# A change to a kernel

A Trainium2 kernel in Tile for eight cores. Each change is traced through the code before it is run; then its result is given, and at the end why.

## The inputs

From the reference program:

~~~python
kernel_name = 'mk_macaron_d1_jaxref_r8_b293f8'
~~~

The reference program's inputs, by name, type and shape, before any split over the cores:

~~~text
L0_attn_x: bfloat16 [2, 2048, 128]
L0_attn_rope_cos: bfloat16 [508, 4]
L0_attn_rope_sin: bfloat16 [508, 4]
L0_attn_wq: bfloat16 [128, 128]
L0_attn_wk: bfloat16 [128, 128]
L0_attn_wv: bfloat16 [128, 128]
L0_attn_wo: bfloat16 [128, 128]
L0_attn_q_norm_w: bfloat16 [8]
L0_attn_k_norm_w: bfloat16 [8]
L0_ffn_gate_w: bfloat16 [8, 128]
L0_ffn_w_gate: bfloat16 [8, 128, 176]
L0_ffn_w_up: bfloat16 [8, 128, 176]
L0_ffn_w_down: bfloat16 [8, 176, 128]
L0_ffn_sw_gate: bfloat16 [128, 176]
L0_ffn_sw_up: bfloat16 [128, 176]
L0_ffn_sw_down: bfloat16 [176, 128]
L0_ffn_shared_gate_w: bfloat16 [1, 128]
~~~

## The kernel

This version passes the check below. Parts that the changes do not touch are left out, as marked.

~~~python
import math
import numpy as np
import ml_dtypes
import concourse.tile as tile
import concourse.bass as bass
from concourse import mybir
A = mybir.ActivationFunctionType
O = mybir.AluOpType
AX = mybir.AxisListType
BF = mybir.dt.bfloat16
F16 = mybir.dt.float16
F32 = mybir.dt.float32
I32 = mybir.dt.int32
GROUPS = [list(range(8))]
NCH = 13
SHIFT = 50.0
BG = 1.8
def input_shard_spec():
    return {}
def _selector():
    s = np.zeros((9, NCH * 128), np.float32)
    for i in range(1584):
        s[i // 176, i] = 1.0
    return s.astype(ml_dtypes.bfloat16)
def _rope_pad():
    t = np.zeros((64, 8), np.float32)
    t[:, 0:4] = 1.0
    return t.astype(ml_dtypes.bfloat16)
class Kern:
    def __init__(self, tc, ins, outs, cp, wp, pp):
        self.tc, self.nc, self.ins, self.out = tc, tc.nc, ins, outs[0]
        self.cp, self.wp, self.pp = cp, wp, pp
    def ps(self, tag, shape, dt, name):
        return self.pp.tile(shape, dt, name=name, tag=tag, bufs=3 if tag == "S" else 1)
    def identity(self):
        nc, cp = self.nc, self.cp
        ones = self.ones = cp.tile([128, 128], F32, name="ones")
        nc.gpsimd.memset(ones[:], 1.0)
        self.mhalf = cp.tile([128, 64], F32, name="mhalf")
        nc.gpsimd.memset(self.mhalf[:], -0.5)
        warm = cp.tile([128, 1], F32, name="warm")
        nc.scalar.activation(warm[:], ones[:, 0:1], A.Silu)
        self.id32 = cp.tile([128, 128], F32, name="id32")
        nc.gpsimd.affine_select(out=self.id32[:], in_=ones[:], compare_op=O.is_equal, fill=0.0, base=0,
                                pattern=[[-1, 128]], channel_multiplier=1)
        self.id16 = cp.tile([128, 128], F16, name="id16")
        nc.gpsimd.tensor_copy(self.id16[:], self.id32[:])
        self.idb = cp.tile([128, 128], BF, name="idb")
        nc.gpsimd.tensor_copy(self.idb[:], self.id32[:])
    def consts(self):
        nc, cp, ins = self.nc, self.cp, self.ins
# ... lines 52 to 54 left out
        warm = self.pewarm = cp.tile([128, 512], BF, name="pe_warm")
        nc.vector.memset(warm[:], 0.0)
        pw = self.ps("S", [128, 2, 512], F32, "pe_warm_out")
        for _ in range(16):
            nc.tensor.matmul(pw[:, 0, :], warm[:, 0:128], warm[:], start=True, stop=True)
        pid = nc.sync.partition_id()
        for h in range(2):
            xb = cp.tile([128, 2, 128], BF, name=f"xb{h}")
# ... lines 63 to 67 left out
        gw = self.gw = cp.tile([9, 128], BF, name="gw")
        nc.scalar.dma_start(out=gw[0:8, :], in_=ins["L0_ffn_gate_w"][:, :])
        nc.scalar.dma_start(out=gw[8:9, :], in_=ins["L0_ffn_shared_gate_w"][:, :])
        self.wg = cp.tile([128, NCH * 128], BF, name="wg")
        self.wu = cp.tile([128, NCH * 128], BF, name="wu")
# ... lines 73 to 76 left out
        self.sel = cp.tile([128, NCH * 128], BF, name="sel")
# ... lines 78 to 80 left out
        self.wd = cp.tile([128, NCH, 128], BF, name="wd")
# ... lines 82 to 84 left out
        wraw = self.wraw = cp.tile([128, 4, 128], BF, name="wraw")
        for i, n in enumerate(("wq", "wk", "wv", "wo")):
            (nc.sync if i % 2 else nc.scalar).dma_start(out=wraw[:, i, :], in_=ins["L0_attn_" + n][:, :])
        nw = cp.tile([128, 2, 8], BF, name="nw")
        for i, n in enumerate(("q_norm_w", "k_norm_w")):
            nc.gpsimd.dma_start(out=nw[:, i, :], in_=ins["L0_attn_" + n][:].unsqueeze(0).broadcast_to([128, 8]))
        dram = self.nc.dram_tensor("rope_tab", [512, 8], BF)
# ... lines 92 to 96 left out
        rb = cp.tile([128, 8], BF, name="rb")
        nc.gpsimd.dma_start(out=rb[0:64, :], in_=padt[:, :])
        nc.gpsimd.dma_start(out=rb[64:128, :], in_=dram[bass.ds(pidg * 64, 64), :])
        self.cos = cp.tile([128, 8], F32, name="cos")
        self.sin = cp.tile([128, 8], F32, name="sin")
# ... lines 102 to 107 left out
        self.wqk = cp.tile([128, 2, 16, 8], F32, name="wqk")
        nc.gpsimd.tensor_scalar(self.wqk[:, 0], nw[:, 0:1, :].broadcast_to([128, 16, 8]), 1.0 / math.sqrt(8.0), None, op0=O.mult)
        nc.gpsimd.tensor_copy(self.wqk[:, 1], nw[:, 1:2, :].broadcast_to([128, 16, 8]))
        self.wcos = cp.tile([128, 2, 16, 8], F32, name="wcos")
        self.wsin = cp.tile([128, 2, 16, 8], F32, name="wsin")
# ... lines 113 to 117 left out
        for h in range(2):
            q = cp.tile([128, 2, 4, 4, 32], F16, name=f"qtok{h}")
            k = cp.tile([128, 2, 2, 4, 32], F16, name=f"ktok{h}")
            v = cp.tile([128, 2, 16, 9], F16, name=f"vown{h}")
# ... lines 122 to 128 left out
            self.kown.append(cp.tile([128, 2, 256], F16, name=f"kown{h}"))
            self.kall.append(cp.tile([128, 8, 2, 256], F16, name=f"kall{h}"))
            self.vall.append(cp.tile([128, 8, 2 * 16 * 9], F16, name=f"vall{h}"))
        self.cTs = [cp.tile([128, 256], F16, name=f"cT{i}") for i in range(2)]
        self.qz = [cp.tile([128, 4, 4, 64], F16, name=f"qz{i}") for i in range(2)]
# ... lines 134 to 137 left out
        self.gwT = None
    def prep_gate(self):
        nc, cp, gw = self.nc, self.cp, self.gw
        pt = self.ps("pv", [128, 9], BF, "pt_gw")
        nc.tensor.transpose(pt[:], gw[:], self.idb[0:9, 0:9])
        self.gwT = cp.tile([128, 9], BF, name="gwT")
        nc.vector.tensor_copy(self.gwT[:, 0:8], pt[:, 0:8])
        nc.vector.tensor_scalar(self.gwT[:, 8:9], pt[:, 8:9], 0.5, None, op0=O.mult)
    def prep_weights(self):
        nc, cp, wraw = self.nc, self.cp, self.wraw
        pw = self.ps("pv", [128, 4, 128], BF, "pt_w")
        for i in range(4):
            nc.tensor.transpose(pw[:, i, :], wraw[:, i, :], self.idb[:])
        self.wqkvo = cp.tile([128, 512], BF, name="wqkvo")
        nc.vector.tensor_copy(self.wqkvo[:], pw[:].rearrange("p a b -> p (a b)"))
    def rsqrt(self, x, scale, eps, n, pre, power=False, pool=True):
        nc, wp = self.nc, self.wp
        v = wp.tile([128, n], F32, name=pre + "_rv", tag=f"rs_v{n}", bufs=2)
        nc.vector.tensor_scalar(v[:], x, scale, eps, op0=O.mult, op1=O.add)
        y = wp.tile([128, n], F32, name=pre + "_rs", tag=f"rs_y{n}", bufs=2)
# ... lines 158 to 160 left out
        sh = wp.tile([128, n], I32, name=pre + "_sh", tag=f"rs_sh{n}", bufs=2)
        nc.vector.tensor_scalar(sh[:], v[:].bitcast(I32), 1, None, op0=O.logical_shift_right)
        nc.vector.tensor_scalar(y[:].bitcast(I32), sh[:], -1.0, float(0x5F3759DF), op0=O.mult, op1=O.add)
        t = wp.tile([128, n], F32, name=pre + "_t", tag=f"rs_t{n}", bufs=2)
# ... lines 165 to 172 left out
        for _ in range(2):
# ... lines 174 to 177 left out
    def ln_steps(self, x, pre, split, res):
        nc, wp = self.nc, self.wp
        g = nc.gpsimd
        st = wp.tile([128, 2, 6], F32, name=pre + "_st", tag="ln_st", bufs=2)
        mv = wp.tile([128, 2, 2], F32, name=pre + "_mv", tag="ln_mv", bufs=2)
# ... lines 183 to 189 left out
        hi = wp.tile([128, 2, 128], F16, name=pre + "_hi", tag="ln_hi", bufs=2)
# ... lines 191 to 196 left out
        xn = wp.tile([128, 2, 128], F32, name=pre + "_xn", tag="ln_xn", bufs=2)
# ... lines 198 to 201 left out
        lo = wp.tile([128, 2, 128], F16, name=pre + "_lo", tag="ln_lo", bufs=2)
# ... lines 203 to 205 left out
    def gating(self, lg, pre, bg, tag="m"):
        nc, wp = self.nc, self.wp
        e = nc.gpsimd if bg else nc.vector
        t8 = wp.tile([128, 2, 8], F32, name=pre + "_t8", tag="f_t8", bufs=2)
        for j in range(2):
            nc.vector.max(t8[:, j, :], lg[:, j, 0:8])
        yield 0.2
        nb = wp.tile([128, 2], F32, name=pre + "_nb", tag="f_nb", bufs=2)
        e.tensor_tensor(nb[:], t8[:, :, 0], t8[:, :, 1], op=O.add)
        e.tensor_scalar(nb[:], nb[:], -0.5, None, op0=O.mult)
        e.memset(t8[:, :, 2:8], 3.0e38)
        yield 0.3, 0.8
        rp = wp.tile([128, 2, 8], F32, name=pre + "_rp", tag="f_rp", bufs=2)
        for j in range(2):
            nc.vector.match_replace(rp[:, j, :], t8[:, j, :], lg[:, j, 0:8], -3.0e38)
        mk = wp.tile([128, 2, 9], F32, name=pre + "_mk", tag="f_mk", bufs=2)
        e.memset(mk[:], 1.0)
        nc.vector.tensor_tensor(mk[:, :, 0:8], rp[:], lg[:, :, 0:8], op=O.not_equal)
        th = wp.tile([128, 2, 9], F32, name=pre + "_th", tag="f_th", bufs=2)
        for j in range(2):
            nc.scalar.activation(th[:, j, 0:8], lg[:, j, 0:8], A.Tanh, bias=nb[:, j:j + 1], scale=1.0)
        nc.scalar.activation(th[:, :, 8], lg[:, :, 8], A.Tanh)
        yield 0.4, 1.0
        c = wp.tile([128, 2, 9], F16, name=pre + "_c", tag="f_c", bufs=2)
        nc.vector.scalar_tensor_tensor(c[:], th[:], 1.0, mk[:], op0=O.add, op1=O.mult)
        yield 0.2, 0.4
        pc = self.ps(tag, [9, 256], F16, pre + "_pc")
        for j in range(2):
            nc.tensor.transpose(pc[:, j * 128:(j + 1) * 128], c[:, j, :], self.id16[:])
        self.cT = self.cTs[self.nc_ % 2]
        self.nc_ += 1
        nc.vector.tensor_copy(self.cT[0:9, :], pc[:])
        yield 0.6
    def spread(self, cT, pre):
        nc = self.nc
        d = nc.dram_tensor(pre + "_cd", [9, 256], F16)
        nc.sync.dma_start(out=d[:, :], in_=cT[0:9, :])
        cb = self.cp.tile([128, NCH, 256], F16, name=pre + "_cb")
        for e in range(9):
            a, end = 176 * e, 176 * e + 176
            while a < end:
                n = min(end, (a // 128 + 1) * 128) - a
                nc.sync.dma_start(out=cb[a % 128:a % 128 + n, a // 128, :], in_=d[e:e + 1, :].broadcast_to([n, 256]))
                a += n
        return cb
    def ffn_bg(self, x, y, pre):
        bg = True
        nc, wp = self.nc, self.wp
        res = []
        yield from self.ln_steps(x, pre, True, res)
        hi, lo = res[0]
        pt = self.ps("m", [128, 4, 128], F16, pre + "_pt")
        for j in range(2):
            nc.tensor.transpose(pt[:, j, :], hi[:, j, :], self.id16[:])
        xT = wp.tile([128, 4, 128], F16, name=pre + "_xT", tag="f_xT", bufs=2)
        for j in range(2):
            nc.tensor.transpose(pt[:, 2 + j, :], lo[:, j, :], self.id16[:])
        nc.vector.tensor_copy(xT[:], pt[:])
        xhT = xT[:, 0:2, :].rearrange("p a b -> p (a b)")
        yield 0.6, 0.3
        pl = self.ps("m", [128, 2, 16], F32, pre + "_pl")
        for j in range(2):
            nc.tensor.matmul(pl[:, j, 0:9], xT[:, j, :], self.gwT[:], start=True, stop=False)
            nc.tensor.matmul(pl[:, j, 0:9], xT[:, 2 + j, :], self.gwT[:], start=False, stop=True)
        lg = wp.tile([128, 2, 9], F32, name=pre + "_lg", tag="f_lg", bufs=2)
        nc.vector.tensor_copy(lg[:], pl[:, :, 0:9])
        yield 0.6, 0.2
        yield from self.gating(lg, pre, bg)
        cT = self.cT
        hh = wp.tile([128, NCH, 256], F16, name=pre + "_h", tag="f_h", bufs=2)
        cb = self.spread(cT, pre)
        for c0 in range(0, NCH, 2):
            n = min(2, NCH - c0)
            rows = 128 if n == 2 else 48
            def mm(w, rhs, name):
                if self.tail:
                    p = self.ps("S", [128, 2, 512], F32, f"{pre}_{name}{c0}")[:, 0, :]
                    for i in range(n):
                        cc = c0 + i
                        nc.tensor.matmul(p[0:rows, i * 256:(i + 1) * 256], w[:, cc * 128:cc * 128 + rows], rhs, start=True, stop=True)
                    return p[0:rows, 0:n * 256]
                p = self.ps("m", [128, 512], F32, f"{pre}_{name}{c0}")
                self.cols += 512
                for i in range(n):
                    cc = c0 + i
                    nc.tensor.matmul(p[0:rows, i * 256:(i + 1) * 256], w[:, cc * 128:cc * 128 + rows], rhs, start=True, stop=True)
                return p[0:rows, 0:n * 256]
            def tl(name):
                return wp.tile([128, 512], F16, name=f"{pre}_{name}{c0}", tag="f_" + name, bufs=2)[0:rows, 0:n * 256]
            hv = hh[0:rows, c0:c0 + n, :].rearrange("p a b -> p (a b)")
            sg = tl("sgb")
            G = mm(self.wg, xhT, "g")
            if self.tail:
                nc.scalar.activation(sg, G, A.Silu)
                yield 0
                U = mm(self.wu, xhT, "u")
# ... lines 302 to 305 left out
            def act(th=th, sg=sg, G=G):
                nc.scalar.activation(th, G, A.Tanh, scale=0.5)
                nc.vector.scalar_tensor_tensor(sg, th, 1.0, G, op0=O.add, op1=O.mult)
            self.deferred.append(act)
            yield 9.0, 1.0
            U = mm(self.wu, xhT, "u")
            nc.vector.scalar_tensor_tensor(hv, U, 0.5, sg, op0=O.mult, op1=O.mult)
            yield 9.0
        for c0 in range(0, NCH, 4):
            m = min(4, NCH - c0)
            rows = 128 if m == 4 else 48
            hv = hh[0:rows, c0:c0 + m, :]
            nc.vector.tensor_tensor(hv, hv, cb[0:rows, c0:c0 + m, :], op=O.mult)
            yield 0.3
        po = self.ps("pv" if self.tail else "m", [128, 2, 128], F32, pre + "_po")
        self.hold = True
        for j in range(2):
            for cc in range(NCH):
                rows = 128 if cc < 12 else 48
                nc.tensor.matmul(po[:, j, :], hh[0:rows, cc, j * 128:(j + 1) * 128], self.wd[0:rows, cc, :], start=(cc == 0), stop=(cc == NCH - 1))
                if cc in (6, 12) and (cc, j) != (12, 1):
                    yield 0.6
        nc.vector.scalar_tensor_tensor(y, po[:], 0.25, x[:], op0=O.mult, op1=O.add)
        self.hold = False
        yield 0.4
    def ffn_fg(self, x, y, pre, power=True, late=False):
        nc, wp, V = self.nc, self.wp, self.nc.vector
        st = wp.tile([128, 2, 6], F32, name=pre + "_st", tag="ln_st", bufs=2)
        mv = wp.tile([128, 2, 2], F32, name=pre + "_mv", tag="ln_mv", bufs=2)
# ... lines 335 to 339 left out
        yield
        if self.gwT is None:
            self.prep_gate()
        hi = wp.tile([128, 2, 128], F16, name=pre + "_hi", tag="ln_hi", bufs=2)
        for j in range(2):
            V.tensor_scalar(hi[:, j, :], x[:, j, :], mv[:, j, 0:1], rs[:, j:j + 1], op0=O.subtract, op1=O.mult)
        yield
        pt = self.ps("S" if late else "m", [128, 4, 128], F16, pre + "_pt")
        xT = wp.tile([128, 4, 128], F16, name=pre + "_xT", tag="f_xT", bufs=2)
        for j in range(2):
            nc.tensor.transpose(pt[:, j, :], hi[:, j, :], self.id16[:])
        V.tensor_copy(xT[:, 0:2], pt[:, 0:2])
        xhT = xT[:, 0:2, :].rearrange("p a b -> p (a b)")
        hh = wp.tile([128, NCH, 256], F16, name=pre + "_h", tag="f_h", bufs=2)
        G, S, C = {}, {}, {}
        def span(p):
            n = 2 if p < 6 else 1
            return 2 * p, n, 128 if n == 2 else 48
        def issue(p):
            c0, n, rows = span(p)
            gu = G[p] = self.ps("S", [128, 2, 512], F32, f"{pre}_gu{p}")
            for a, w in ((0, self.wg), (1, self.wu)):
                for i in range(n):
                    cc = c0 + i
                    nc.tensor.matmul(gu[0:rows, a, i * 256:(i + 1) * 256], w[:, cc * 128:cc * 128 + rows], xhT, start=True, stop=True)
            S[p] = wp.tile([128, 512], F16, name=f"{pre}_sg{p}", tag="f_sgl" if late else "f_sg", bufs=7 if late else 4)
            nc.scalar.activation(S[p][0:rows, 0:n * 256], gu[0:rows, 0, 0:n * 256], A.Silu)
        def mult(p):
            c0, n, rows = span(p)
            hv = hh[0:rows, c0:c0 + n, :].rearrange("p a b -> p (a b)")
            V.tensor_tensor(hv, G[p][0:rows, 1, 0:n * 256], S[p][0:rows, 0:n * 256], op=O.mult)
        def spread(c0):
            m = min(4, NCH - c0)
            rows = 128 if m == 4 else 48
            cs = wp.tile([128, 4, 256], F16, name=f"{pre}_cs{c0}", tag="f_cs", bufs=2)
            CB = self.ps("S", [128, 2, 512], F32, f"{pre}_cb{c0}")
            cv = CB[:].rearrange("p a b -> p (a b)")
            for i in range(m):
                cc = c0 + i
                nc.tensor.matmul(cv[0:rows, i * 256:(i + 1) * 256], self.sel[:, cc * 128:cc * 128 + rows], self.cT[:], start=True, stop=True)
            C[c0] = cs[0:rows, 0:m].rearrange("p a b -> p (a b)")
            nc.scalar.copy(C[c0], cv[0:rows, 0:m * 256])
        def weigh(c0):
            m = min(4, NCH - c0)
            rows = 128 if m == 4 else 48
            hv = hh[0:rows, c0:c0 + m, :].rearrange("p a b -> p (a b)")
            V.tensor_tensor(hv, hv, C[c0], op=O.mult)
        def down(c0):
            for j in range(2):
                for cc in range(c0, min(c0 + 4, NCH)):
                    rows = 128 if cc < 12 else 48
                    nc.tensor.matmul(po[j][:, 0:128], hh[0:rows, cc, j * 128:(j + 1) * 128], self.wd[0:rows, cc, :], start=(cc == 0), stop=(cc == NCH - 1))
        def low():
            xn = wp.tile([128, 2, 128], F32, name=pre + "_xn", tag="ln_xn", bufs=2)
            for j in range(2):
                V.tensor_scalar(xn[:, j, :], x[:, j, :], mv[:, j, 0:1], rs[:, j:j + 1], op0=O.subtract, op1=O.mult)
            lo = wp.tile([128, 2, 128], F16, name=pre + "_lo", tag="ln_lo", bufs=2)
            V.tensor_tensor(lo[:], xn[:], hi[:], op=O.subtract)
            return lo
        def logits(lo, pt, tag="m"):
            for j in range(2):
                nc.tensor.transpose(pt[:, 2 + j, :], lo[:, j, :], self.id16[:])
            V.tensor_copy(xT[:, 2:4], pt[:, 2:4])
            pl = self.ps(tag, [128, 2, 16], F32, pre + "_pl")
            for j in range(2):
                nc.tensor.matmul(pl[:, j, 0:9], xT[:, j, :], self.gwT[:], start=True, stop=False)
                nc.tensor.matmul(pl[:, j, 0:9], xT[:, 2 + j, :], self.gwT[:], start=False, stop=True)
            lg = wp.tile([128, 2, 9], F32, name=pre + "_lg", tag="f_lg", bufs=2)
            return lg, pl
        def rest():
            lo = low()
            yield
            pt = self.ps("m", [128, 4, 128], F16, pre + "_pt2")
            for j in range(2):
                nc.tensor.transpose(pt[:, 2 + j, :], lo[:, j, :], self.id16[:])
            V.tensor_copy(xT[:, 2:4], pt[:, 2:4])
            yield 0.6, 0.3
            pl = self.ps("m", [128, 2, 16], F32, pre + "_pl")
            for j in range(2):
                nc.tensor.matmul(pl[:, j, 0:9], xT[:, j, :], self.gwT[:], start=True, stop=False)
                nc.tensor.matmul(pl[:, j, 0:9], xT[:, 2 + j, :], self.gwT[:], start=False, stop=True)
            lg = wp.tile([128, 2, 9], F32, name=pre + "_lg", tag="f_lg", bufs=2)
            V.tensor_copy(lg[:], pl[:, :, 0:9])
            yield 0.6, 0.2
            yield from self.gating(lg, pre, True)
            C["cb"] = self.spread(self.cT, pre)
            yield 0.1, 8.0
        def rest2():
            cb = C["cb"]
            for c0 in range(0, NCH, 4):
                m = min(4, NCH - c0)
                rows = 128 if m == 4 else 48
                hv = hh[0:rows, c0:c0 + m, :]
                V.tensor_tensor(hv, hv, cb[0:rows, c0:c0 + m, :], op=O.mult)
                yield 0.2
            po = self.ps("m", [128, 2, 128], F32, pre + "_po")
            self.hold = True
            for j in range(2):
                for cc in range(NCH):
                    rows = 128 if cc < 12 else 48
                    nc.tensor.matmul(po[:, j, :], hh[0:rows, cc, j * 128:(j + 1) * 128], self.wd[0:rows, cc, :], start=(cc == 0), stop=(cc == NCH - 1))
                    if cc in (6, 12) and (cc, j) != (12, 1):
                        yield 0.6
            V.scalar_tensor_tensor(y[:], po[:], 0.25, x[:], op0=O.mult, op1=O.add)
            self.hold = False
            yield 0.4, 0.3
        yield
        if late:
            self.rest, self.rest2 = rest, rest2
            for p in range(7):
                issue(p)
                c0, n, rows = span(p)
                su = wp.tile([128, 512], F16, name=f"{pre}_su{p}", tag="f_su", bufs=7)[0:rows, 0:n * 256]
                nc.scalar.copy(su, G[p][0:rows, 1, 0:n * 256])
                hv = hh[0:rows, c0:c0 + n, :].rearrange("p a b -> p (a b)")
                nc.gpsimd.tensor_tensor(hv, su, S[p][0:rows, 0:n * 256], op=O.mult)
                yield
            return
        for p in range(3):
            issue(p)
        lo = low()
        mult(0)
        lg, pl = logits(lo, pt)
        mult(1)
        issue(3)
        V.tensor_copy(lg[:], pl[:, :, 0:9])
        yield
        g = self.gating(lg, pre, False)
        next(g)
        mult(2)
        issue(4)
        next(g)
        mult(3)
        issue(5)
        next(g)
        yield
        mult(4)
        next(g)
        run(g)
        spread(0)
        mult(5)
        issue(6)
        yield
        po = [self.ps(t, [128, 512], F32, f"{pre}_po{t}") for t in ("m", "pv")]
        weigh(0)
        spread(4)
        mult(6)
        down(0)
        weigh(4)
        yield
        spread(8)
        down(4)
        spread(12)
        weigh(8)
        down(8)
        weigh(12)
        yield
        down(12)
        for j in range(2):
            V.scalar_tensor_tensor(y[:, j], po[j][:, 0:128], 0.25, x[:, j, :], op0=O.mult, op1=O.add)
        yield
    def qkv(self, x, h, bg):
        nc, wp, e = self.nc, self.wp, self.nc.vector
        pre = f"a{h}"
        if bg:
            res = []
            yield from self.ln_steps(x, pre, False, res)
            hi = res[0][0]
        else:
            st = wp.tile([128, 2, 6], F32, name=pre + "_st", tag="ln_st", bufs=2)
            mv = wp.tile([128, 2, 2], F32, name=pre + "_mv", tag="ln_mv", bufs=2)
# ... lines 511 to 516 left out
            hi = wp.tile([128, 2, 128], F16, name=pre + "_hi", tag="ln_hi", bufs=2)
            for j in range(2):
                e.tensor_scalar(hi[:, j, :], x[:, j, :], mv[:, j, 0:1], rs[:, j:j + 1], op0=O.subtract, op1=O.mult)
        pt = self.ps("m", [128, 2, 128], F16, pre + "_pt")
        for j in range(2):
            nc.tensor.transpose(pt[:, j, :], hi[:, j, :], self.id16[:])
        xT = wp.tile([128, 2, 128], F16, name=pre + "_xT", tag="a_xT", bufs=2)
        nc.vector.tensor_copy(xT[:], pt[:])
        yield 0.6, 0.3
        raw = wp.tile([128, 2, 384], F32, name=pre + "_raw", tag="a_raw", bufs=1)
        sq = wp.tile([128, 2, 256], F32, name=pre + "_sq", tag="a_sq", bufs=1)
        if bg:
            for j in range(2):
                p = self.ps("m", [128, 512], F32, f"{pre}_qkv{j}")
                nc.tensor.matmul(p[:, 0:384], xT[:, j, :], self.wqkvo[:, 0:384], start=True, stop=True)
                nc.vector.tensor_copy(raw[:, j], p[:, 0:384])
                yield 0.8
            nc.gpsimd.tensor_copy(self.vown[h][:, :, :, 0:8], raw[:, :, 256:384].rearrange("p j (h d) -> p j h d", d=8))
            nc.vector.tensor_tensor(sq[:], raw[:, :, 0:256], raw[:, :, 0:256], op=O.mult)
            yield 0.4
        else:
            ps = [self.ps("m", [128, 512], F32, pre + "_qkv0"), self.ps("pv", [128, 512], F32, pre + "_qkv1")]
            for j in range(2):
                nc.tensor.matmul(ps[j][:, 0:384], xT[:, j, :], self.wqkvo[:, 0:384], start=True, stop=True)
            for j in range(2):
                nc.scalar.activation(sq[:, j, :], ps[j][:, 0:256], A.Square)
            for j in range(2):
                nc.scalar.copy(raw[:, j, 0:256], ps[j][:, 0:256])
            for j in range(2):
                nc.scalar.copy(self.vown[h][:, j, :, 0:8], ps[j][:, 256:384].rearrange("p (h d) -> p h d", d=8))
            yield
        v5 = "p (t g s) d -> p t g (s d)"
        ss = wp.tile([128, 2, 2, 16], F32, name=pre + "_ss", tag="a_ss", bufs=2)
        for a in range(2):
            nc.vector.tensor_reduce(ss[:, a], sq[:, :, 128 * a:128 * a + 128].rearrange("p j (h d) -> p j h d", d=8), axis=AX.X, op=O.add)
        rs2 = self.rsqrt(ss[:].rearrange("p a j h -> p (a j h)"), 0.125, 1e-6, 64, pre, False, bg)
        yield 0.6, 2.0
        for a in (1, 0):
            p = f"{pre}{a}"
            rs = rs2[:, 32 * a:32 * a + 32]
            qn = wp.tile([128, 32, 8], F32, name=p + "_qn", tag="a_qn", bufs=2)
            src = raw[:, :, 128 * a:128 * a + 128].rearrange("p j (h d) -> p j h d", d=8)
            e.tensor_tensor(qn[:].rearrange("p (j h) d -> p j h d", j=2), src, rs.rearrange("p (j h) -> p j h", j=2).unsqueeze(3).broadcast_to([128, 2, 16, 8]), op=O.mult)
            t1 = wp.tile([128, 16, 8], F32, name=p + "_t1", tag="a_t1", bufs=2)
            t2 = wp.tile([128, 16, 8], F32, name=p + "_t2", tag="a_t2", bufs=2)
# ... lines 562 to 564 left out
            t1v, t2v = t1[:].rearrange(v5, t=2, g=4), t2[:].rearrange(v5, t=2, g=4)
            if bg:
                yield 0.5
            if a:
                e.tensor_tensor(self.ktok[h][:, 0, :, :, 0:16], t1v, t2v, op=O.add)
                e.tensor_tensor(self.ktok[h][:, 1, :, :, 0:16], qn[:, 16:32].rearrange(v5, t=2, g=4), self.wqk[:, 1].rearrange(v5, t=2, g=4), op=O.mult)
                if bg:
                    yield 0.4, 0.5
                pk = self.ps("m", [128, 2, 256], F16, pre + "_pk")
                for t in range(2):
                    for j in range(2):
                        nc.tensor.transpose(pk[:, t, j * 128:(j + 1) * 128], self.ktok[h][:, j, t].rearrange("p g c -> p (g c)"), self.id16[:])
                nc.vector.tensor_copy(self.kown[h][:], pk[:])
                self.exchange(h)
                yield 0.8
            else:
                w = self.wqk[:, 0].rearrange(v5, t=2, g=4)
                q1 = qn[:, 16:32].rearrange(v5, t=2, g=4)
                for hg in range(4):
                    t, s = divmod(hg, 2)
                    sl = slice(8 * s, 8 * s + 8)
                    e.tensor_tensor(self.qtok[h][:, 0, hg, :, sl], t1v[:, t, :, sl], t2v[:, t, :, sl], op=O.add)
                    (nc.gpsimd if bg else e).tensor_tensor(self.qtok[h][:, 1, hg, :, sl], q1[:, t, :, sl], w[:, t, :, sl], op=O.mult)
                    if not hg and not bg:
                        yield
                yield 0.4, 0.6
    def qT(self, h, hg, name, pool, tag):
        nc = self.nc
        pq = self.ps("m", [128, 256], F16, f"{name}_pq")
        for j in range(2):
            nc.tensor.transpose(pq[:, j * 128:(j + 1) * 128], self.qtok[h][:, j, hg].rearrange("p g c -> p (g c)"), self.id16[:])
        t = pool.tile([128, 256], F16, name=name, tag=tag, bufs=8)
        nc.vector.tensor_copy(t[:], pq[:])
        return t
    def exchange(self, h):
        with self.tc.collective(replica_groups=GROUPS, shared_outs=[self.kall[h][:], self.vall[h][:]], sems=2) as cc:
            sk, sv = cc.sems
            n = cc.remote_dma_broadcast_einops(self.kall[h][:].rearrange("p r t k -> p r (t k)"), self.kown[h][:].rearrange("p t k -> p (t k)"), remote_sem=sk, repeat="R p f -> S p R f")
            m = cc.remote_dma_broadcast_einops(self.vall[h][:], self.vown[h][:].rearrange("p j h d -> p (j h d)"), remote_sem=sv, repeat="R p f -> S p R f")
            cc.wait_inc(sk, n, acquire=[self.kall[h][:]])
            cc.wait_inc(sv, m, acquire=[self.vall[h][:]])
    def max_hg(self, h, hg):
        nc = self.nc
# ... lines 608 to 622 left out
        m8 = self.wp.tile([128, 4, 2], F32, name=f"m8{h}{hg}", tag="m8", bufs=3)
# ... lines 624 to 626 left out
            pm = [self.ps("S", [128, 2, 512], F32, f"pm{h}{hg}{p}")[:, 0, :] for p in range(2)]
            for p in range(2):
                nc.tensor.matmul(pm[p], blk(1, p), self.kall[h][:, :, t, 64:128], start=True, stop=True)
            pn = self.ps("S", [128, 2, 512], F32, f"pn{h}{hg}")[:, 0, 0:384].rearrange("p (a b) -> p a b", a=6)
# ... lines 631 to 638 left out
        for i, k in enumerate((3, 0, 2)):
            for p in range(2):
                nc.tensor.matmul(pn[:, 2 * i + p, :], blk(k, p), ks, start=True, stop=True)
        for p in range(2 if first else 0):
            nc.vector.reduce_max(m8[:, 0, p:p + 1], pm[p], axis=AX.X)
        nc.vector.tensor_reduce(m8[:, 1:4].rearrange("p a b -> p (a b)"), pn, axis=AX.X, op=O.max)
        e = nc.vector if first else nc.gpsimd
        q = self.qtok[h]
        for u in range(2):
            for half in range(2):
                e.tensor_scalar(q[64 * half:64 * half + 64, :, hg, u::2, 16], m8[64 * u:64 * u + 64, 2 - 2 * half:4 - 2 * half, :],
                                -1.0, -SHIFT, op0=O.mult, op1=O.add)
        if not first:
            yield 0.9, 1.0
        self.qt[h, hg] = self.qT(h, hg, f"qT{h}{hg}", self.wp, "qT")
        yield 0.6, 0.3
    def finish_hg(self, h, hg):
        nc, wp = self.nc, self.wp
        t, s = divmod(hg, 2)
        ot = wp.tile([128, 256], F32, name=f"ot{h}{hg}", tag="t_ot", bufs=2)
        nc.vector.tensor_copy(ot[:], self.pv)
        yield 0.35
        pot = self.ps("m", [128, 2, 4, 32], F32, f"pot{h}{hg}")
        for j in range(2):
            nc.tensor.transpose(pot[:, j].rearrange("p g c -> p (g c)"), ot[:, j * 128:(j + 1) * 128], self.id32[:])
        rl = self.rl[:, h, hg]
        nc.vector.reciprocal(rl, pot[:, :, :, 8])
        nc.vector.tensor_tensor(self.at[h][:, :, t, :, s, :], pot[:, :, :, 0:8], rl.unsqueeze(3).broadcast_to([128, 2, 4, 8]), op=O.mult)
        yield 0.5
    def project(self, h):
        nc, wp = self.nc, self.wp
        pa = self.ps("m", [128, 2, 128], F16, f"pa{h}")
        for j in range(2):
            nc.tensor.transpose(pa[:, j, :], self.at[h][:, j].rearrange("p t g s d -> p (t g s d)"), self.id16[:])
        aT = wp.tile([128, 2, 128], F16, name=f"aT{h}", tag="t_aT", bufs=2)
        nc.vector.tensor_copy(aT[:], pa[:])
        yield 0.6, 0.4
        pw = self.ps("m", [128, 2, 128], F32, f"pw{h}")
        for j in range(2):
            nc.tensor.matmul(pw[:, j, :], aT[:, j, :], self.wqkvo[:, 384:512], start=True, stop=True)
        nc.vector.tensor_tensor(self.x2[h][:], pw[:], self.x1[h][:], op=O.add)
        yield 0.6, 0.4
    def scores(self, h, hg, r):
        nc = self.nc
        t = hg // 2
        qT = self.qt[h, hg]
        S = [self.ps("S", [128, 2, 512], F32, f"S{h}{hg}{r}{sp}") for sp in range(2)]
        for j in range(2):
            for g in range(4):
                nc.tensor.matmul(S[g // 2][:, g % 2, j * 256:(j + 1) * 256], self.kall[h][32 * g:32 * g + 32, r, t, j * 128:(j + 1) * 128],
                                 qT[32 * g:32 * g + 32, :], start=True, stop=True, tile_position=(32 * g, 0))
        return S
    def exps(self, h, hg, r, S):
        P = []
        for sp in range(2):
            p = self.wp.tile([128, 2, 512], BF, name=f"P{h}{hg}{r}{sp}", tag="P", bufs=6)
            self.nc.scalar.activation(p[:], S[sp][:], A.Exp)
            P.append(p)
            if not sp:
                self.flush()
        return P
    def busy(self):
        self.nc.tensor.matmul(self.pvb[:, 256:512], self.pewarm[:, 0:128], self.pewarm[:, 0:256], start=False, stop=False, skip_group_check=True)
        self.cols += 256
    def flush(self):
        for f in self.deferred:
            f()
        self.deferred.clear()
    def step(self, bg, force=False):
        self.flush()
        self.force = force
        return next(bg, 9.0)
    def values(self, h, hg, r, P):
        t, s = divmod(hg, 2)
        v = self.vall[h][:, r, :].rearrange("p (j h d) -> p j h d", j=2, d=9)
        for j in range(2):
            for g in range(4):
                self.nc.tensor.matmul(self.pv[32 * g:32 * g + 9, :], v[:, j, 8 * t + 2 * g + s, :], P[g // 2][:, g % 2, j * 256:(j + 1) * 256],
                                      start=(r == 0 and j == 0), stop=(r == 7 and j == 1), tile_position=(0, 32 * g))
    def attention(self, bg):
        seq = [(h, hg, r) for h in range(2) for hg in range(4) for r in range(8)]
        S = self.scores(*seq[0])
        prev = fin = None
        for i, (h, hg, r) in enumerate(seq):
            self.now = i
            left = BG
            late = bool(self.deferred)
            P = self.exps(h, hg, r, S)
            if i + 1 < len(seq):
                n = seq[i + 1]
                while (n[0], n[1]) not in self.qt:
                    self.step(bg, True)
                S = self.scores(*n)
            if fin:
                run(fin)
                self.finished.add(done)
                left -= 0.9
                fin = None
            elif not late:
                left -= self.step(bg)
            if prev is not None:
                self.values(*prev)
                if prev[2] == 7:
                    while self.hold:
                        self.step(bg, True)
                    done = prev[0:2]
                    fin = self.finish_hg(*done)
                    next(fin)
            prev = (h, hg, r, P)
            self.now = i + 0.5
            while left >= 0.6:
                left -= self.step(bg)
            while self.cols < 768:
                self.busy()
            self.cols = 0
        self.values(*prev)
        self.flush()
        while self.hold:
            self.step(bg, True)
        run(self.finish_hg(1, 3))
        self.force = True
    def attention_exact(self, h):
        nc, wp = self.nc, self.wp
        for hg in range(4):
            nc.vector.memset(self.qtok[h][:, :, hg, :, 16], 0.0)
            q0 = self.qT(h, hg, f"qX{h}{hg}", wp, "q0")
            em = wp.tile([128, 2, 2, 4], F32, name=f"em{h}{hg}", tag="em", bufs=2)
            for g in range(4):
                for j in range(2):
                    for p in range(2):
                        pm = self.ps("S", [128, 2, 512], F32, f"em{h}{hg}{g}{j}{p}")
                        for i in range(2):
                            r0 = 4 * p + 2 * i
                            nc.tensor.matmul(pm[:, i, :], q0[32 * g:32 * g + 32, 128 * j:128 * j + 128],
                                             self.kall[h][32 * g:32 * g + 32, r0:r0 + 2, hg // 2, :], start=True, stop=True, tile_position=(32 * g, 0))
                        nc.vector.reduce_max(em[:, p, j, g:g + 1], pm[:].rearrange("p a b -> p (a b)"), axis=AX.X)
            nc.vector.tensor_tensor(em[:, 0], em[:, 0], em[:, 1], op=O.max)
            nc.vector.tensor_scalar(self.qtok[h][:, :, hg, :, 16], em[:, 0], -1.0, None, op0=O.mult)
            self.qt[h, hg] = self.qT(h, hg, f"qE{h}{hg}", self.wp, "qT")
            for r in range(8):
                self.values(h, hg, r, self.exps(h, hg, r, self.scores(h, hg, r)))
            for _ in self.finish_hg(h, hg):
                pass
    def check(self):
        nc, cp = self.nc, self.cp
        rl = self.rl[:].rearrange("p a b c d -> p (a b c d)")
        ok = cp.tile([128, 64], F32, name="ok")
        nc.vector.tensor_scalar(ok[:], rl, 1.0e-36, None, op0=O.is_ge)
        nc.vector.scalar_tensor_tensor(ok[:], rl, 1.0e25, ok[:], op0=O.is_le, op1=O.mult)
        cnt = cp.tile([128, 1], F32, name="okc")
        nc.vector.reduce_sum(cnt[:], ok[:], axis=AX.X)
        pc = self.ps("m", [1, 1], F32, "okp")
        nc.tensor.matmul(pc[:], cnt[:], self.ones[:, 0:1], start=True, stop=True)
        bad = cp.tile([1, 1], I32, name="bad")
        nc.vector.tensor_scalar(bad[:], pc[:], -1.0, 8192.0, op0=O.mult, op1=O.add)
        return nc.values_load(bad[0:1, 0:1], min_val=0, max_val=8192)
    def chain(self, *gens):
        for g in gens:
            yield from g
    def output(self):
        nc = self.nc
        ya = self.cp.tile([128, 8, 512], BF, name="yall")
        with self.tc.collective(replica_groups=GROUPS, shared_outs=[ya[:]], sems=1) as cc:
            (s,) = cc.sems
            n = cc.remote_dma_broadcast_einops(ya[:], self.y[:].rearrange("p h j c -> p (h j c)"), remote_sem=s, repeat="R p f -> S p R f")
            cc.wait_inc(s, n, acquire=[ya[:]])
        yv = ya[:].rearrange("p r (h j c) -> p r h j c", h=2, j=2)
        for h in range(2):
            o = self.out[h]
            (nc.sync, nc.scalar)[h].dma_start(out=o[512:1536].rearrange("(r p) c -> p r c", p=128), in_=yv[:, :, h, 1, :])
            (nc.scalar, nc.sync)[h].dma_start(out=o[0:512].rearrange("(r p) c -> p r c", p=64), in_=yv[0:64, :, h, 0, :])
            nc.gpsimd.dma_start(out=o[1536:2048].rearrange("(r p) c -> p r c", p=64), in_=yv[64:128, :, h, 0, :])
def run(g):
    for _ in g:
        pass
def kernel(tc, ins, outs):
    with tc.sbuf_pool(name="cp", bufs=1) as cp, tc.sbuf_pool(name="wp", bufs=2) as wp, tc.psum_pool(name="pp", bufs=1) as pp:
        k = Kern(tc, ins, outs, cp, wp, pp)
        k.qt, k.nz, k.finished, k.deferred, k.now, k.force, k.cols = {}, 0, set(), [], 0, False, 0
        k.at = [cp.tile([128, 2, 2, 4, 2, 8], F16, name=f"at{h}") for h in range(2)]
        k.x1 = [cp.tile([128, 2, 128], F32, name=f"x1{h}") for h in range(2)]
        k.x2 = [cp.tile([128, 2, 128], F32, name=f"x2{h}") for h in range(2)]
        k.y = cp.tile([128, 2, 2, 128], BF, name="yb")
        k.rl = cp.tile([128, 2, 4, 2, 4], F32, name="rl")
        k.consts()
        E = mybir.EngineType
        def merge(*gens):
            gens, ready, last = list(gens), {g: 0.0 for g in gens}, None
            while gens:
                if k.hold:
                    g = last
                else:
                    able = [g for g in gens if k.force or ready[g] <= k.now]
                    if not able:
                        yield 9.0
                        continue
                    g = able[0]
                c = next(g, None)
                last = g
                gens.remove(g)
                if c is None:
                    continue
                gens.append(g)
                c, d = c if isinstance(c, tuple) else (c, 0.0)
                ready[g] = k.now + d
                yield c
        def batch1(rest):
            yield from rest
            yield from k.rest2()
            yield from k.qkv(k.x1[1], 1, True)
        def maxes(h, hgs):
            for hg in hgs:
                yield from k.max_hg(h, hg)
        def batch0():
            while (0, 3) not in k.finished:
                yield 0.0, 0.5
            yield from k.project(0)
            yield from k.ffn_bg(k.x2[0], k.y[:, 0], "f20")
        def work(rest):
            yield from merge(maxes(0, (1, 2, 3)), batch1(rest))
            yield from merge(maxes(1, range(4)), batch0())
        def adv(g, n=1):
            for _ in range(n):
                next(g, None)
        nc = tc.nc
        with tc.manual_schedule(engines={E.PE, E.Activation, E.DVE}):
            run(k.ffn_fg(k.x0[0], k.x1[0], "f10", False))
            qa = k.qkv(k.x1[0], 0, False)
            fb = k.ffn_fg(k.x0[1], k.x1[1], "f11", True, True)
            adv(qa)
            k.prep_weights()
            for g, n in ((fb, 1), (qa, 1), (fb, 1), (qa, 1), (fb, 1), (qa, 1), (fb, 5), (qa, 1), (fb, 2)):
                adv(g, n)
            adv(qa)
            gm = k.max_hg(0, 0)
            adv(gm)
            ex = wp.tile([128, 1], F32, name="exp_set")
            nc.scalar.activation(ex[:], k.id32[:, 0:1], A.Exp)
            run(qa)
            run(fb)
            rest = k.rest()
            adv(rest)
            run(gm)
            k.pvb = k.ps("pv", [128, 512], F32, "pv")
            nc.vector.memset(k.pvb[:], 0.0)
            k.pv = k.pvb[:, 0:256]
            bg = work(rest)
            k.attention(bg)
            k.tail = True
            run(k.project(1))
            ft = k.ffn_fg(k.x2[1], k.y[:, 1], "f21")
            for _ in range(5):
                adv(ft)
                adv(bg, 2)
            run(bg)
            bad = k.check()
            run(ft)
        with tc.If(bad != 0):
            for h in range(2):
                k.pv = k.ps("pv", [128, 256], F32, f"pvx{h}")[:]
                nc.vector.memset(k.pv, 0.0)
                k.attention_exact(h)
                run(k.project(h))
                run(k.ffn_fg(k.x2[h], k.y[:, h], f"g2{h}"))
        k.output()
~~~

## The check

Each version is built for the chip and then run in the instruction-level simulator with its race detector on. The run must end, and the outputs must be finite and agree with the reference within bounds. A version can fail by a data race, a semaphore race, a deadlock, NaN or inf, wrong values, a read of memory that it has not written, or a refusal by the build. The simulator fills memory that was never written with NaN and refuses most reads of bytes that still belong to an earlier tile. Tile gives a tile its slot at its first write; tiles of one tag take their slots in the order in which the code first writes them, while other ready work may be reordered; a deadlock over slots is found when the kernel is built.

## Change 1, to the kernel above

~~~diff
--- before.py
+++ after.py
@@ -368,17 +368,19 @@
             c0, n, rows = span(p)
             hv = hh[0:rows, c0:c0 + n, :].rearrange("p a b -> p (a b)")
             V.tensor_tensor(hv, G[p][0:rows, 1, 0:n * 256], S[p][0:rows, 0:n * 256], op=O.mult)
-        def spread(c0):
+        def spread(c0, copy=True):
             m = min(4, NCH - c0)
             rows = 128 if m == 4 else 48
-            cs = wp.tile([128, 4, 256], F16, name=f"{pre}_cs{c0}", tag="f_cs", bufs=2)
             CB = self.ps("S", [128, 2, 512], F32, f"{pre}_cb{c0}")
             cv = CB[:].rearrange("p a b -> p (a b)")
             for i in range(m):
                 cc = c0 + i
                 nc.tensor.matmul(cv[0:rows, i * 256:(i + 1) * 256], self.sel[:, cc * 128:cc * 128 + rows], self.cT[:], start=True, stop=True)
-            C[c0] = cs[0:rows, 0:m].rearrange("p a b -> p (a b)")
-            nc.scalar.copy(C[c0], cv[0:rows, 0:m * 256])
+            C[c0] = cv[0:rows, 0:m * 256]
+            if copy:
+                cs = wp.tile([128, 4, 256], F16, name=f"{pre}_cs{c0}", tag="f_cs", bufs=2)
+                C[c0] = cs[0:rows, 0:m].rearrange("p a b -> p (a b)")
+                nc.scalar.copy(C[c0], cv[0:rows, 0:m * 256])
         def weigh(c0):
             m = min(4, NCH - c0)
             rows = 128 if m == 4 else 48
@@ -396,16 +398,6 @@
             lo = wp.tile([128, 2, 128], F16, name=pre + "_lo", tag="ln_lo", bufs=2)
             V.tensor_tensor(lo[:], xn[:], hi[:], op=O.subtract)
             return lo
-        def logits(lo, pt, tag="m"):
-            for j in range(2):
-                nc.tensor.transpose(pt[:, 2 + j, :], lo[:, j, :], self.id16[:])
-            V.tensor_copy(xT[:, 2:4], pt[:, 2:4])
-            pl = self.ps(tag, [128, 2, 16], F32, pre + "_pl")
-            for j in range(2):
-                nc.tensor.matmul(pl[:, j, 0:9], xT[:, j, :], self.gwT[:], start=True, stop=False)
-                nc.tensor.matmul(pl[:, j, 0:9], xT[:, 2 + j, :], self.gwT[:], start=False, stop=True)
-            lg = wp.tile([128, 2, 9], F32, name=pre + "_lg", tag="f_lg", bufs=2)
-            return lg, pl
         def rest():
             lo = low()
             yield
@@ -455,45 +447,52 @@
                 nc.gpsimd.tensor_tensor(hv, su, S[p][0:rows, 0:n * 256], op=O.mult)
                 yield
             return
-        for p in range(3):
-            issue(p)
+        issue(0)
+        issue(1)
         lo = low()
+        for j in range(2):
+            nc.tensor.transpose(pt[:, 2 + j, :], lo[:, j, :], self.id16[:])
+        issue(2)
+        V.tensor_copy(xT[:, 2:4], pt[:, 2:4])
         mult(0)
-        lg, pl = logits(lo, pt)
-        mult(1)
+        pl = self.ps("m", [128, 2, 16], F32, pre + "_pl")
+        for j in range(2):
+            nc.tensor.matmul(pl[:, j, 0:9], xT[:, j, :], self.gwT[:], start=True, stop=False)
+            nc.tensor.matmul(pl[:, j, 0:9], xT[:, 2 + j, :], self.gwT[:], start=False, stop=True)
+        lg = wp.tile([128, 2, 9], F32, name=pre + "_lg", tag="f_lg", bufs=2)
         issue(3)
         V.tensor_copy(lg[:], pl[:, :, 0:9])
         yield
         g = self.gating(lg, pre, False)
         next(g)
-        mult(2)
+        next(g)
+        mult(1)
         issue(4)
         next(g)
+        mult(2)
+        issue(5)
+        yield
+        next(g)
         mult(3)
-        issue(5)
-        next(g)
-        yield
+        issue(6)
+        run(g)
         mult(4)
-        next(g)
-        run(g)
-        spread(0)
+        po = [self.ps(t, [128, 512], F32, f"{pre}_po{t}") for t in ("m", "pv")]
+        spread(0, False)
         mult(5)
-        issue(6)
-        yield
-        po = [self.ps(t, [128, 512], F32, f"{pre}_po{t}") for t in ("m", "pv")]
-        weigh(0)
         spread(4)
         mult(6)
-        down(0)
-        weigh(4)
         yield
         spread(8)
+        weigh(0)
+        down(0)
+        spread(12, False)
+        weigh(4)
         down(4)
-        spread(12)
+        yield
         weigh(8)
         down(8)
         weigh(12)
-        yield
         down(12)
         for j in range(2):
             V.scalar_tensor_tensor(y[:, j], po[j][:, 0:128], 0.25, x[:, j, :], op0=O.mult, op1=O.add)
@@ -755,7 +754,6 @@
         self.flush()
         while self.hold:
             self.step(bg, True)
-        run(self.finish_hg(1, 3))
         self.force = True
     def attention_exact(self, h):
         nc, wp = self.nc, self.wp
@@ -787,27 +785,38 @@
         nc.vector.scalar_tensor_tensor(ok[:], rl, 1.0e25, ok[:], op0=O.is_le, op1=O.mult)
         cnt = cp.tile([128, 1], F32, name="okc")
         nc.vector.reduce_sum(cnt[:], ok[:], axis=AX.X)
-        pc = self.ps("m", [1, 1], F32, "okp")
-        nc.tensor.matmul(pc[:], cnt[:], self.ones[:, 0:1], start=True, stop=True)
-        bad = cp.tile([1, 1], I32, name="bad")
-        nc.vector.tensor_scalar(bad[:], pc[:], -1.0, 8192.0, op0=O.mult, op1=O.add)
-        return nc.values_load(bad[0:1, 0:1], min_val=0, max_val=8192)
+        all_ = cp.tile([128, 8], F32, name="okall")
+        with self.tc.collective(replica_groups=GROUPS, shared_outs=[all_[:]], sems=1) as cc:
+            (s,) = cc.sems
+            n = cc.remote_dma_broadcast_einops(all_[:].rearrange("p (r f) -> p r f", r=8), cnt[:], remote_sem=s, repeat="R p f -> S p R f")
+            cc.wait_inc(s, n, acquire=[all_[:]])
+        yield
+        tot = cp.tile([128, 1], F32, name="oktot")
+        nc.vector.reduce_sum(tot[:], all_[:], axis=AX.X)
+        pc = self.ps("S", [128, 2, 512], F32, "okp")[0:1, 0, 0:1]
+        nc.tensor.matmul(pc, tot[:], self.ones[:, 0:1], start=True, stop=True)
+        self.bad = cp.tile([1, 1], I32, name="bad")
+        nc.vector.tensor_scalar(self.bad[:], pc, -1.0, 65536.0, op0=O.mult, op1=O.add)
+        yield
+    def warm(self, n):
+        for _ in range(n):
+            self.nc.tensor.matmul(self.pw[:, 0, 0:256], self.pewarm[:, 0:128], self.pewarm[:, 0:256], start=True, stop=True)
     def chain(self, *gens):
         for g in gens:
             yield from g
-    def output(self):
+    def output(self, h, name=""):
         nc = self.nc
-        ya = self.cp.tile([128, 8, 512], BF, name="yall")
+        ya = self.cp.tile([128, 8, 256], BF, name=f"yall{h}{name}")
         with self.tc.collective(replica_groups=GROUPS, shared_outs=[ya[:]], sems=1) as cc:
             (s,) = cc.sems
-            n = cc.remote_dma_broadcast_einops(ya[:], self.y[:].rearrange("p h j c -> p (h j c)"), remote_sem=s, repeat="R p f -> S p R f")
+            n = cc.remote_dma_broadcast_einops(ya[:], self.y[:, h].rearrange("p j c -> p (j c)"), remote_sem=s, repeat="R p f -> S p R f")
             cc.wait_inc(s, n, acquire=[ya[:]])
-        yv = ya[:].rearrange("p r (h j c) -> p r h j c", h=2, j=2)
-        for h in range(2):
-            o = self.out[h]
-            (nc.sync, nc.scalar)[h].dma_start(out=o[512:1536].rearrange("(r p) c -> p r c", p=128), in_=yv[:, :, h, 1, :])
-            (nc.scalar, nc.sync)[h].dma_start(out=o[0:512].rearrange("(r p) c -> p r c", p=64), in_=yv[0:64, :, h, 0, :])
-            nc.gpsimd.dma_start(out=o[1536:2048].rearrange("(r p) c -> p r c", p=64), in_=yv[64:128, :, h, 0, :])
+        yv = ya[:].rearrange("p r (j c) -> p r j c", j=2)
+        o = self.out[h]
+        e = (nc.sync, nc.scalar, nc.gpsimd) if h else (nc.sync, nc.sync, nc.sync)
+        e[0].dma_start(out=o[512:1536].rearrange("(r p) c -> p r c", p=128), in_=yv[:, :, 1, :])
+        e[1].dma_start(out=o[0:512].rearrange("(r p) c -> p r c", p=64), in_=yv[0:64, :, 0, :])
+        e[2].dma_start(out=o[1536:2048].rearrange("(r p) c -> p r c", p=64), in_=yv[64:128, :, 0, :])
 def run(g):
     for _ in g:
         pass
@@ -854,6 +863,8 @@
                 yield 0.0, 0.5
             yield from k.project(0)
             yield from k.ffn_bg(k.x2[0], k.y[:, 0], "f20")
+            k.output(0)
+            yield 0.1
         def work(rest):
             yield from merge(maxes(0, (1, 2, 3)), batch1(rest))
             yield from merge(maxes(1, range(4)), batch0())
@@ -885,14 +896,21 @@
             bg = work(rest)
             k.attention(bg)
             k.tail = True
-            run(k.project(1))
+            k.pw = k.ps("S", [128, 2, 512], F32, "pe_warm_tail")
+            k.warm(4)
+            fin, pr = k.finish_hg(1, 3), k.project(1)
             ft = k.ffn_fg(k.x2[1], k.y[:, 1], "f21")
-            for _ in range(5):
-                adv(ft)
-                adv(bg, 2)
+            ck = k.check()
+            for g, n in ((fin, 4), (fin, 4), (pr, 3), (pr, 6), (ft, 0), (ck, 12), (ft, 0)):
+                adv(g)
+                k.warm(n)
             run(bg)
-            bad = k.check()
+            adv(ft)
+            adv(ft)
+            adv(ft)
+            adv(ck)
             run(ft)
+        bad = nc.values_load(k.bad[0:1, 0:1], min_val=0, max_val=65536)
         with tc.If(bad != 0):
             for h in range(2):
                 k.pv = k.ps("pv", [128, 256], F32, f"pvx{h}")[:]
@@ -900,4 +918,5 @@
                 k.attention_exact(h)
                 run(k.project(h))
                 run(k.ffn_fg(k.x2[h], k.y[:, h], f"g2{h}"))
-        k.output()
+            k.output(0, "x")
+        k.output(1)
~~~

### Trace

1. Hunks in diff order.
   - `spread(c0, copy=True)`: tag "S" tile `CB`. The `f_cs` tile and `nc.scalar.copy` now run only when `copy` is set; otherwise `C[c0]` is the PSUM view.
   - `logits` is removed and its body is inlined with tags "m" and `f_lg`.
   - The `ffn_fg` body reorders `issue`, `mult`, `spread`, `weigh`, `down`, the gating steps and the yields.
   - `attention`: `run(self.finish_hg(1, 3))` is removed.
   - `check`: now a generator with a collective into `okall` [128,8], a `yield`, then "S" tile `okp`, `self.bad`, and constant 65536.
   - `warm(n)`: matmuls into `self.pw`.
   - `output(h, name)`: one half each, `yall` [128,8,256].
   - `batch0`: `k.output(0)`.
   - Main tail: `pe_warm_tail` in "S", interleaved `fin`, `pr`, `ft`, `ck`; `values_load` after the manual block; outputs 0 (again in the If) and 1.

2. `spread` without a copy. `weigh` runs `V.tensor_tensor(hv, hv, C[c0], op=O.mult)` with `hv` in SBUF and `C[0]` in PSUM fp32. The Trainium skill's PSUM page allows one PSUM tensor input to a VectorE instruction, and there is exactly one. For c0=0, `cv[0:128, 0:1024]` matches `hv` at 4×256. For c0=12, m=1 and rows=48, `cv[0:48, 0:256]` matches. Legal.

3. Inlined logits. The removed block wrote `pt[:, 2+j]`, copied to `xT[:, 2:4]`, then made `pl` and `lg`. All of these lines exist again before `V.tensor_copy(lg[:], pl[:, :, 0:9])`. Tag "m" has one slot: `pt` is last read by the `xT[:, 2:4]` copy, which precedes the first write of `pl`. `pl` is read before gating's `pc`, and `pc` is copied inside `run(g)` before `po` is made. Gating stops at five yields; the calls are next, next, next, next, then `run`, which makes `pc`. Every piece has its producer.

4. Slots of tag "S" in `ffn_fg` alone. `bufs=3 if tag == "S"`, and each slot is 2×512 fp32, two banks; with "m" and "pv" that fills eight banks.
   - issue(0), issue(1), issue(2): G0, G1, G2 fill all three.
   - mult(0) frees G0, issue(3) takes it: G1, G2, G3. First yield after `lg`.
   - mult(1), issue(4), mult(2), issue(5): G3, G4, G5. Second yield.
   - mult(3), issue(6): G4, G5, G6. mult(4), spread(0): G5, G6, CB0. mult(5), spread(4): G6, CB0, CB4. mult(6), spread(8): CB0, CB4, CB8. weigh(0) frees CB0; the scalar copies free CB4 and CB8; spread(12) fits.
   With no outside tile inserted, each new tile has an earlier release. `f_cs` now holds only cs4 and cs8, in two slots.

5. Removed finish in `attention`. The tail's `fin = k.finish_hg(1, 3)` takes its place. Its first advance copies `self.pv` to `ot`; the second makes `pot`, `rl` and `at`. Two advances of `pr` then cover `pa` and `pw`, writing `x2[1]` before `ft` reads it. `self.hold` is false when the tail starts, so no background `po` is open in "m". The `ot` copy is also emitted before `run(bg)`.

6. `pe_warm_tail`. Its first write is in `k.warm(4)` and its last is the `k.warm(12)` after `ck`; the next `k.warm(0)` emits nothing. No other "S" tile is made in that loop: `fin` and `pr` use "m", `ft` makes only statistics and `hi`, and the first part of `ck` uses no PSUM. The slot is free again for `run(bg)`. It is never read, so its contents do not matter.

7. Check arithmetic. `ok` is [128,64], so each core contributes 8192 and eight contribute 65536. `tot` sums eight columns and the ones matmul sums 128 partitions; `-1.0` and `65536.0` give 0 when all are good. `rl` for (1,3) is written by `fin` before `ck` starts. The branch is now the same on all cores.

8. Where does `adv(ck)` fall inside `ft`? Printed yields of `ffn_fg`: A after the statistics, B after `hi`, C before `if late`, D after the `lg` copy, E after `issue(5)`. The loop advances `ft` twice, reaching B. Three more `adv(ft)` reach C, D and E. Then `adv(ck)` emits:
   `tot` reduce_sum, `pc = self.ps("S", ...)`, the matmul into `pc`, and the `self.bad` tensor_scalar. Only afterwards does `run(ft)` emit `next(g)` and `mult(3)`.

9. Is an "S" slot free for `okp` at E? By step 4, G3, G4 and G5 are live. G3's second half is still to be read by `V.tensor_tensor(hv, G[p][0:rows, 1, ...], ...)` in mult(3), G4's by mult(4), G5's by mult(5). All three slots are taken. The `okp` matmul on PE must wait for the release of one, the earliest being G3 after mult(3).

10. Can mult(3) run first? The code is inside `tc.manual_schedule(engines={E.PE, E.Activation, E.DVE})`, which names DVE and PE, so their program order is what the code writes. On DVE the order is `tot` reduce_sum, `self.bad` tensor_scalar, later gating work, mult(3). The `self.bad` instruction reads `pc`, so it waits for the `okp` matmul. The chain is: matmul needs G3's slot; the slot needs mult(3); mult(3) stands behind `self.bad` on DVE; `self.bad` needs the matmul. This is a cycle.

11. Could a left-out yield (lines 335 to 339) change the stop? Those lines are hidden in the statistics part. The passing driver advances `fb` by 1, 1, 1, 5 and 2, ten in all, matching A, B, C plus seven loop yields. If one extra yield existed, the stop would be D, where G1, G2, G3 are live and mult(1) lies after `ck`: the same cycle. The finding survives either count.

12. Remaining places. `output(0)` in `batch0` follows the `ffn_bg` write of `k.y[:, 0]`. `output(1)` follows `run(ft)`. The second `output(0, "x")` uses its own `yall0x`. The collective inside `tc.If` is reached equally by all cores; whether the builder accepts it there, the Trainium skill does not say. `yall` tiles total 12 KiB against 8 KiB before, small growth. `values_load` reads `k.bad`, written in `adv(ck)`.

13. Weighing. The arithmetic, the operands and the in-function slot order hold. The slot cycle among `okp`, G3, mult(3) and `self.bad` does not depend on timing, since the order on PE and DVE is fixed by the manual block. It would be met when slots are allocated at build, before any output exists. The residual doubts are how freely the manual block may move mult(3), and the collective in the If. The forecast is a deadlock over tag "S".

Verdict before the run: it deadlocks (chance of passing: 8 in 100).

### Result

The version deadlocked.

~~~text
concourse.bass_interp.DeadlockException: Deadlock detected!
Tile okp_2985 (needed by I-2986, InstMatmult from kernel.py::797) is waiting for a slot of tag 'S' of pool 'pp' (bufs=3); all of that tag's slots are held by f21_gu3_2942, f21_gu4_2958, f21_gu5_2976.
If the tiles on a line above must be live at the same time, raise bufs= for their tag or give some of them another tag.
Core 0, ins I-2988, InstTensorScalarPtr from kernel.py::799 deadlocked waiting for instruction I-2986, InstMatmult from kernel.py::797 to complete in instruction I-2988
Core 0, ins I-2990, InstTensorScalarPtr from kernel.py::230 deadlocked waiting for instruction I-2988, InstTensorScalarPtr from kernel.py::799 to start in instruction I-2990
Core 0, ins I-2991, InstTensorTensor from kernel.py::370 deadlocked waiting for instruction I-2990, InstTensorScalarPtr from kernel.py::230 to start in instruction I-2991
Core 0, ins I-2993, InstMatmult from kernel.py::364 deadlocked waiting for instruction I-2986, InstMatmult from kernel.py::797 to start in instruction I-2993
Core 0, ins I-2994, InstMatmult from kernel.py::364 deadlocked waiting for instruction I-2986, InstMatmult from kernel.py::797 to start in instruction I-2994
Core 0, ins I-2994, InstMatmult from kernel.py::364 deadlocked waiting for instruction I-2993, InstMatmult from kernel.py::364 to start in instruction I-2994
Core 0, ins I-2996, InstActivation from kernel.py::366 deadlocked waiting for instruction I-2994, InstMatmult from kernel.py::364 to complete in instruction I-2996
Core 0, ins I-2996, InstActivation from kernel.py::366 deadlocked waiting for instruction I-2993, InstMatmult from kernel.py::364 to complete in instruction I-2996
Core 0, ins I-2996, InstActivation from kernel.py::366 deadlocked waiting for instruction I-2986, InstMatmult from kernel.py::797 to start in instruction I-2996
Core 0, ins I-2998, InstMatmult from kernel.py::234 deadlocked waiting fo
~~~

## Trying a fix

Steps 9 and 10 found this cycle. In the message okp_2985 is the new tile, f21_gu3_2942, f21_gu4_2958 and f21_gu5_2976 hold the slots, and I-2991 is mult(3), held behind I-2988. The repair must give okp a slot outside tag "S"; "m" is free there.

~~~diff
--- before.py
+++ after.py
@@ -794,5 +794,5 @@
         tot = cp.tile([128, 1], F32, name="oktot")
         nc.vector.reduce_sum(tot[:], all_[:], axis=AX.X)
-        pc = self.ps("S", [128, 2, 512], F32, "okp")[0:1, 0, 0:1]
+        pc = self.ps("m", [1, 1], F32, "okp")[:]
         nc.tensor.matmul(pc, tot[:], self.ones[:, 0:1], start=True, stop=True)
         self.bad = cp.tile([1, 1], I32, name="bad")
~~~

At that stop pl, the last tile of tag "m", has been read by the lg copy, and the gating's pc comes later. The okp matmul therefore gets the slot, and the bad instruction frees it before pc. PSUM stays at eight banks. The remaining risk is a fault hidden behind this one, such as the added collectives, especially the one inside the If. The slot order after this point has been counted and holds, so passing is likely. Chance of passing: 80 in 100.

The patched version passed the check.

The run confirms that with `okp` in "m" the patched version builds and passes; it was not run on a chip. The patch cures the fault and keeps every part of the change but the move of `okp` from "m" to "S". The try's "must" was too strong: resuming `ck` at a point where "S" has a free slot would break this cycle too, though no run tried it. It gives up no overlap that the code shows: the next "m" tile, gating's `pc`, already waits for DVE work behind `self.bad`. The added collectives pass as one whole, and no run tested them alone. No second place needs mending.

## Why change 1 failed

A tile waits for a slot of its tag while the holders are live: that rule comes from the message, and the fixed order of PE and DVE from the code. Before the change `okp` came from "m", and `check` ran whole after five advances of `ft`. At that point `mult(3)` was already written before `issue(5)`, so "S" even had a slot to spare.

On a chip. The build stops while the instructions are being ordered, so no program exists and nothing reaches a chip.

The trace in hindsight. Steps 8 to 10 decided it, and they hold. Recounted, 8 × 8192 = 65536 in step 7, ten `fb` advances in step 11 and 3 × 4 KiB = 12 KiB in step 12 hold too. Step 11 hedged over the left-out statistics lines; the holders named in the message settle that the stop is the yield after `issue(5)`. Step 13's doubt about moving `mult(3)` is settled by the same message. The doubt in step 12 about the collective in the If is settled as far as the build goes, since the patched version keeps it and passes.

To carry over. When a generator is resumed between the stages of another under a fixed engine order, list the live tiles of each tag at that yield. If a new tile finds no free slot, check that the release it needs does not stand, in that order, behind an instruction that writes the new tile or waits for it. A release already written ahead of the new tile's first write is the simple safe case.
